# A change to a kernel

A Trainium2 kernel in Tile for eight cores. Each change is traced through the code before it is run; then its result is given, and at the end why.

## The inputs

From the reference program:

~~~python
kernel_name = 'mk_sandwich_d1_jaxref_r8_9ef7e9'
~~~

The reference program's inputs, by name, type and shape, before any split over the cores:

~~~text
L0_attn_x: bfloat16 [16, 512, 128]
L0_attn_w_qkv: bfloat16 [384, 128]
L0_attn_b_qkv: bfloat16 [384]
L0_attn_w_g1: bfloat16 [8, 128]
L0_attn_b_g1: bfloat16 [8]
L0_attn_w_g2: bfloat16 [128, 8]
L0_attn_b_g2: bfloat16 [128]
L0_attn_w_out: bfloat16 [128, 128]
L0_attn_b_out: bfloat16 [128]
L0_attn_ln_g: bfloat16 [128]
L0_attn_ln_b: bfloat16 [128]
L0_ffn_router_w: bfloat16 [8, 128]
L0_ffn_rg: bfloat16 [8, 128, 512]
L0_ffn_ru: bfloat16 [8, 128, 512]
L0_ffn_rd: bfloat16 [8, 512, 128]
L0_ffn_sg: bfloat16 [128, 1024]
L0_ffn_su: bfloat16 [128, 1024]
L0_ffn_sd: bfloat16 [1024, 128]
~~~

## The kernel

This version passes the check below.

~~~python
import math
import numpy as np
import concourse.bass as bass
from concourse import mybir
F32 = mybir.dt.float32
BF = mybir.dt.bfloat16
FH = mybir.dt.float16
ALU = mybir.AluOpType
ACT = mybir.ActivationFunctionType
AX = mybir.AxisListType
ENG = mybir.EngineType
RG = [list(range(8))]
CAP = 1280
SET_LN = "natural_log_exp_and_others"
SET_EXP = "exp_and_others"
SET_SILU = "silu_and_others"
POOL_STEPS = (1, 3, 20, 23, 26)
def input_shard_spec():
    return {"L0_attn_x": (("core_a", "core_b", "hbm"), None, None)}
def _pack(parts):
    off, cols, n = {}, [], 0
    for k, v in parts.items():
        off[k] = (n, v.shape[1])
        n += v.shape[1]
        cols.append(v)
    return np.concatenate(cols, 1).astype(np.float16), off
def _consts():
    q = np.arange(128)
    early = {"ident": np.eye(128)}
    sel = np.zeros((128, 3, 128))
    sel[0, 0] = 1
    sel[2, 1] = 1
    sel[3, 2] = 1
    early["sel"] = sel.reshape(128, 384)
    early["ltm"] = np.tile(np.r_[np.ones(8), np.zeros(8)], (128, 1))
    late = {"hmask": ((q[:, None] // 8) == (q[None, :] // 8)) * 1.0}
    late["L"] = (q[:, None] < q[None, :]) * 1.0
    late["iota"] = np.tile(np.repeat(np.arange(64) + 1, 8), (128, 1))
    return _pack(early), _pack(late)
def kernel(tc, ins, outs):
    nc = tc.nc
    early, late = _consts()
    with (
        tc.sbuf_pool(name="sb", bufs=1) as sb,
        tc.sbuf_pool(name="wk", bufs=4) as wk,
        tc.psum_pool(name="ps", bufs=2) as pp,
        nc.allow_low_precision(reason="small integer counts are exact in fp16"),
    ):
        def ps(tag, shape, dt=F32):
            return pp.tile(shape, dt, tag="ps" + tag, name="ps" + tag)
        def st(shape, dt, name):
            return sb.tile(shape, dt, name=name)
        with tc.manual_schedule(engines={ENG.Activation}):
            env = _attention(tc, ins, st, wk, ps, early, late)
        with tc.manual_schedule(engines={ENG.Activation, ENG.PE}):
            _ffn(tc, ins, outs[0], st, wk, ps, env)
class Env:
    pass
def _attention(tc, ins, st, wk, ps, early, late):
    nc = tc.nc
    V, S, P, T = nc.vector, nc.scalar, nc.gpsimd, nc.tensor
    (earr, eoff), (larr, loff) = early, late
    e_dram = nc.inline_tensor(earr, name="c_early")
    l_dram = nc.inline_tensor(larr, name="c_late")
    pid = V.partition_id()
    env = Env()
    xsrc = ins["L0_attn_x"].rearrange("j (p u g) f -> u (j p) (g f)", p=64, u=2)
    xs = [st([128, 4, 128], BF, f"xs{h}") for h in range(2)]
    for h, eng in enumerate((nc.sync, nc.scalar)):
        eng.dma_start(out=xs[h][:].rearrange("p g f -> p (g f)"), in_=xsrc[h])
    ce = st([128, earr.shape[1]], FH, "ce")
    nc.sync.dma_start(out=ce[:], in_=e_dram[:])
    def load(name, shape, src, eng=nc.sync, dt=BF):
        t = st(shape, dt, name)
        eng.dma_start(out=t[:], in_=src)
        return t
    warm = st([128, 128], FH, "warm")
    P.memset(warm[:], 0.0)
    wqkv = load("wqkv", [128, 3, 128], ins["L0_attn_w_qkv"][:, :].rearrange("(t o) h -> o t h", t=3), nc.scalar)
    brow = st([7, 128], BF, "brow")
    P.dma_start(out=brow[0:3, :], in_=ins["L0_attn_b_qkv"][:].rearrange("(t o) -> t o", t=3))
    for n, k in enumerate(["b_out", "b_g2", "ln_g", "ln_b"]):
        P.dma_start(out=brow[3 + n:4 + n, :], in_=ins["L0_attn_" + k][:].unsqueeze(0))
    wg2 = load("wg2", [128, 8], ins["L0_attn_w_g2"][:, :])
    wg1 = load("wg1", [8, 128], ins["L0_attn_w_g1"][:, :])
    bg1 = load("bg1", [8, 1], ins["L0_attn_b_g1"][:].unsqueeze(1))
    wout = load("wout", [128, 128], ins["L0_attn_w_out"][:, :])
    rw = load("rw", [8, 128], ins["L0_ffn_router_w"][:, :])
    cl = load("cl", [128, larr.shape[1]], l_dram[:], dt=FH)
    env.sg = load("sg", [128, 1024], ins["L0_ffn_sg"][:, :])
    env.su = load("su", [128, 1024], ins["L0_ffn_su"][:, :])
    env.sd = load("sd", [128, 8, 128], ins["L0_ffn_sd"][:, :].rearrange("(p c) f -> p c f", c=8))
    env.rg = load("rg", [128, 8, 512], ins["L0_ffn_rg"][:, :, :].rearrange("e h i -> h e i"))
    env.ru = load("ru", [128, 8, 512], ins["L0_ffn_ru"][:, :, :].rearrange("e h i -> h e i"))
    env.rd = load("rd", [128, 8, 4, 128], ins["L0_ffn_rd"][:, :, :].rearrange("e (p c) f -> p e c f", c=4))
    def C(k):
        if k in eoff:
            o, n = eoff[k]
            return ce[:, o:o + n]
        o, n = loff[k]
        return cl[:, o:o + n]
    env.C = C
    ident = C("ident")
    selc = C("sel").rearrange("p (t q) -> p t q", t=3)
    def cst(val, name, shape=(128, 1), dt=F32):
        t = st(list(shape), dt, name)
        P.memset(t[:], val)
        return t
    epsc = cst(1e-5, "epsc")
    eps2 = cst(float(np.finfo(np.float32).eps), "eps2")
    lnk = cst(-math.log(128.0), "lnk")
    onesb = cst(1.0, "onesb", (128, 2), BF)
    env.epsc, env.eps2 = epsc, eps2
    S.preload_act_table_set(SET_LN)
    def stats(src, name):
        s6 = st([128, 4, 6], F32, name + "_st")
        mv = st([128, 4, 2], F32, name + "_mv")
        for g in range(4):
            V.bn_stats(s6[:, g, :], src(g))
        for g in range(4):
            V.bn_aggr(mv[:, g, :], s6[:, g, :])
        return mv
    def rstd(dst, src, bias, scale=1.0, ebias=None):
        kw = {} if ebias is None else {"bias": ebias}
        S.activation(dst, src, ACT.Ln, bias=bias, scale=scale)
        S.activation(dst, dst, ACT.Exp, scale=-0.5, **kw)
    env.stats, env.rstd = stats, rstd
    mv1, rs1 = [], []
    for h in range(2):
        mv1.append(stats(lambda g: xs[h][:, g, :], f"l1{h}"))
        r = st([128, 4], F32, f"rs1{h}")
        rstd(r[:], mv1[h][:, :, 1], epsc[:])
        rs1.append(r)
    S.preload_act_table_set(SET_EXP)
    identb = st([128, 128], BF, "identb")
    V.tensor_copy(identb[:], ident)
    wT_ps = ps("M", [128, 3, 128], BF)
    for t in (1, 0, 2):
        T.transpose(wT_ps[:, t, :], wqkv[:, t, :], identb[:])
    wT = st([128, 3, 128], BF, "wT")
    V.tensor_copy(wT[:], wT_ps[:])
    xnT = []
    for h in range(2):
        xn = st([128, 4, 128], FH, f"xn{h}")
        tp = ps("G", [128, 4, 128], FH)
        for g in range(4):
            V.tensor_scalar(xn[:, g, :], xs[h][:, g, :], mv1[h][:, g, 0:1], rs1[h][:, g:g + 1], ALU.subtract, ALU.mult)
            T.transpose(tp[:, g, :], xn[:, g, :], ident)
        xt = st([128, 4, 128], FH, f"xnT{h}")
        if h == 0:
            S.copy(xt[:], tp[:])
        else:
            V.tensor_copy(xt[:], tp[:])
        xnT.append(xt)
    mx = st([128, 2, 2], F32, "mx")
    for h in range(2):
        kp = ps("U", [128, 4, 128])
        T.matmul(kp[:], wT[:, 1, :], xnT[h][:], start=True, stop=True)
        V.tensor_reduce(mx[:, :, h], kp[:].rearrange("c g (j t) -> c j g t", j=2), AX.XY, ALU.max)
    nm = st([128, 2], FH, "nm")
    V.tensor_reduce(nm[:], mx[:], AX.X, ALU.max, negate=True)
    nmb = st([128, 2, 64], FH, "nmb")
    V.tensor_copy(nmb[:], nm[:].unsqueeze(2).to_broadcast([128, 2, 64]))
    sm_ps = ps("M", [128, 256], BF)
    T.transpose(sm_ps[0:8, 0:128], wg2[:], identb[:])
    T.transpose(sm_ps[:, 128:136], rw[:], identb[0:8, 0:8])
    T.transpose(sm_ps[:, 136:143], brow[:], identb[0:7, 0:7])
    wg2T = st([8, 128], BF, "wg2T")
    V.tensor_copy(wg2T[:], sm_ps[0:8, 0:128])
    env.rwT = st([128, 8], BF, "rwT")
    V.tensor_copy(env.rwT[:], sm_ps[:, 128:136])
    bcol = st([128, 7], F32, "bcol")
    V.tensor_copy(bcol[:], sm_ps[:, 136:143])
    wg_ps = ps("M", [128, 136])
    T.matmul(wg_ps[:, 0:128], wg1[:], wg2T[:], start=True, stop=True)
    T.matmul(wg_ps[:, 128:129], wg2T[:], bg1[:], start=True, stop=True)
    wgT = st([128, 128], FH, "wgT")
    V.tensor_copy(wgT[:], wg_ps[:, 0:128])
    gbh = st([128, 1], F32, "gbh")
    V.tensor_tensor(gbh[:], wg_ps[:, 128:129], bcol[:, 4:5], ALU.add)
    V.tensor_scalar(gbh[:], gbh[:], 0.5, None, ALU.mult)
    kbs = []
    for h in range(2):
        kb = ps("L", [128, 4, 128])
        for g in range(4):
            T.matmul(kb[:, g, :], xnT[h][:, g, :], wT[:, 1, :], start=(g == 0), stop=False, skip_group_check=True)
        kbs.append(kb)
    th1 = []
    for h in range(2):
        gp = ps("G", [128, 4, 128])
        T.matmul(gp[:], wgT[:], xnT[h][:], start=True, stop=True)
        th = wk.tile([128, 4, 128], FH, name="th")
        S.activation(th[:], gp[:], ACT.Tanh, bias=gbh[:], scale=0.5)
        t1 = st([128, 4, 128], FH, f"th1{h}")
        V.tensor_scalar(t1[:], th[:], 1.0, None, ALU.add)
        th1.append(t1)
    ek = []
    for h in range(2):
        T.matmul(kbs[h][:], nmb[:].rearrange("c j t -> c (j t)"), ident.unsqueeze(1).to_broadcast([128, 4, 128]), start=False, stop=True, skip_group_check=True)
        e = st([128, 4, 128], FH, f"ek{h}")
        S.activation(e[:], kbs[h][:], ACT.Exp)
        ek.append(e)
    v1 = []
    for h in range(2):
        v = st([128, 4, 132], FH, f"v1{h}")
        P.memset(v[:, :, 128:132], 1.0 / 32)
        vp = ps("U", [128, 4, 128])
        for g in range(4):
            T.matmul(vp[:, g, :], xnT[h][:, g, :], wT[:, 2, :], start=True, stop=True)
        V.tensor_copy(v[:, :, 0:128], vp[:])
        v1.append(v)
    qs = []
    for h in range(2):
        qp = ps("G", [128, 4, 128])
        T.matmul(qp[:], brow[:], selc[0:7, 0:1, :].to_broadcast([7, 4, 128]), start=True, stop=False)
        T.matmul(qp[:], wT[:, 0, :], xnT[h][:], start=False, stop=True)
        tq = wk.tile([128, 4, 128], FH, name="tq")
        S.activation(tq[:], qp[:], ACT.Tanh, scale=0.5)
        q = st([128, 4, 128], FH, f"qs{h}")
        V.scalar_tensor_tensor(q[:], tq[:], 1.0, qp[:], ALU.add, ALU.mult)
        qs.append(q)
    S.preload_act_table_set(SET_LN)
    hmask = C("hmask")
    bv_ps = ps("M", [128, 128])
    T.matmul(bv_ps[:], selc[0:7, 1, :], brow[:], start=True, stop=True)
    bvm = st([128, 128], F32, "bvm")
    V.tensor_tensor(bvm[:], bv_ps[:], hmask, ALU.mult)
    bvr = st([128, 1], F32, "bvr")
    V.tensor_reduce(bvr[:], bvm[:], AX.X, ALU.add)
    V.tensor_scalar(bvr[:], bvr[:], 1.0 / 128, None, ALU.mult)
    V.tensor_scalar(bvm[:], bvm[:], bvr[:], 32.0, ALU.subtract, ALU.mult)
    kvc = st([128, 2, 128], FH, "kvc")
    km = st([128, 2, 128], F32, "km")
    kr = st([128, 2], F32, "kr")
    rc = st([128, 2], F32, "rc")
    kv = [ps("U", [128, 132]) for _ in range(2)]
    for g in range(8):
        for j in range(2):
            sl = slice(64 * j, 64 * j + 64)
            T.matmul(kv[j][:, 0:130], ek[g // 4][sl, g % 4, :], v1[g // 4][sl, g % 4, 0:130], start=(g == 0), stop=(g == 7))
    for j in range(2):
        V.reciprocal(rc[:, j:j + 1], kv[j][:, 128:129])
        V.scalar_tensor_tensor(km[:, j, :], kv[j][:, 0:128], rc[:, j:j + 1], hmask, ALU.mult, ALU.mult)
    V.tensor_reduce(kr[:], km[:], AX.X, ALU.add)
    V.tensor_scalar(kr[:], kr[:], 1.0 / 128, None, ALU.mult)
    for j in range(2):
        V.scalar_tensor_tensor(kvc[:, j, :], km[:, j, :], kr[:, j:j + 1], bvm[:], ALU.subtract, ALU.add)
    wo_ps = ps("M", [128, 128], BF)
    T.transpose(wo_ps[:], wout[:], identb[:])
    wo_m = st([128, 1], F32, "wo_m")
    V.tensor_reduce(wo_m[:], wo_ps[:], AX.X, ALU.add)
    V.tensor_scalar(wo_m[:], wo_m[:], 1.0 / 128, None, ALU.mult)
    woc = st([128, 128], F32, "woc")
    V.tensor_scalar(woc[:], wo_ps[:], wo_m[:], None, ALU.subtract)
    W1 = st([128, 128], FH, "W1")
    P.tensor_scalar(W1[:], woc[:], bcol[:, 5:6], None, ALU.mult)
    W2 = st([128, 128], FH, "W2")
    P.tensor_scalar(W2[:], woc[:], bcol[:, 6:7], 0.5, ALU.mult, ALU.mult)
    bm = st([7, 1], F32, "bm")
    V.tensor_reduce(bm[:], brow[:], AX.X, ALU.add)
    V.tensor_scalar(bm[:], bm[:], 1.0 / 128, None, ALU.mult)
    browc = st([7, 128], FH, "browc")
    V.tensor_scalar(browc[:], brow[:], bm[:], None, ALU.subtract)
    Bp = []
    for h in range(2):
        b = ps("L", [128, 4, 128])
        T.matmul(b[:], selc[0:7, 2, :], browc[:].unsqueeze(1).to_broadcast([7, 4, 128]), start=True, stop=False, skip_group_check=True)
        for g in range(4):
            T.matmul(b[:, g, :], th1[h][:, g, :], W2[:], start=False, stop=(g == 3), skip_group_check=True)
        bs = st([128, 4, 128], F32, f"Bs{h}")
        S.copy(bs[:], b[:])
        Bp.append(bs)
    ops, sqs = [], []
    for h in range(2):
        op = ps("G", [128, 4, 128])
        for j in range(2):
            T.matmul(op[:, :, 64 * j:64 * j + 64], kvc[:, j, :], qs[h][:, :, 64 * j:64 * j + 64], start=(j == 0), stop=(j == 1), skip_group_check=True)
        sq = wk.tile([128, 4, 128], BF, name="sq")
        S.activation(sq[:], op[:], ACT.Square)
        ops.append(op)
        sqs.append(sq)
    x1, aa, sss = [], [], []
    for h in range(2):
        vps = ps("M", [128, 4])
        for g in range(4):
            T.matmul(vps[:, g:g + 1], sqs[h][:, g, :], onesb[:, 0:1], start=True, stop=True)
        r0 = st([128, 4], F32, f"r0{h}")
        rstd(r0[:], vps[:], epsc[:], 1.0 / (128 * 4096), lnk[:])
        u = wk.tile([128, 4, 128], FH, name="u")
        V.tensor_tensor(u[:], ops[h][:], th1[h][:], ALU.mult)
        Ap = ps("U", [128, 4, 128])
        for g in range(4):
            T.matmul(Ap[:, g, :], u[:, g, :], W1[:], start=True, stop=True)
        a = st([128, 4, 128], F32, f"a{h}")
        for g in range(4):
            V.scalar_tensor_tensor(a[:, g, :], Ap[:, g, :], r0[:, g:g + 1], Bp[h][:, g, :], ALU.mult, ALU.add)
        aa.append(a)
    for h in range(2):
        ss = st([128, 4], F32, f"ss{h}")
        for g in range(4):
            dump = wk.tile([128, 128], BF, name="dump")
            S.activation(dump[:], aa[h][:, g, :], ACT.Square, accum_out=ss[:, g:g + 1])
        r1 = st([128, 4], F32, f"r1{h}")
        rstd(r1[:], ss[:], epsc[:], 1.0 / 128)
        x = st([128, 4, 128], F32, f"x1{h}")
        for g in range(4):
            V.scalar_tensor_tensor(x[:, g, :], aa[h][:, g, :], r1[:, g:g + 1], xs[h][:, g, :], ALU.mult, ALU.add)
        x1.append(x)
    env.x1 = x1
    lt = st([128, 8], F32, "lt")
    o = eoff["ltm"][0]
    V.tensor_copy(lt[:], ce[:, bass.ds(o + 8 - pid, 8)])
    env.AB = st([128, 8, 128], FH, "AB")
    for d in range(8):
        P.tensor_scalar(env.AB[:, d, :], ident, lt[:, d:d + 1], None, ALU.mult)
    P.tensor_tensor(env.AB[:], env.AB[:], C("L").unsqueeze(1).to_broadcast([128, 8, 128]), ALU.add)
    wps = ps("M", [128, 128])
    for _ in range(60):
        T.matmul(wps[:], warm[:], warm[:], start=True, stop=True)
    return env
def _ffn(tc, ins, out, st, wk, ps, env):
    nc = tc.nc
    V, S, P, T = nc.vector, nc.scalar, nc.gpsimd, nc.tensor
    C, stats, rstd = env.C, env.stats, env.rstd
    ident = C("ident")
    xr = [st([128, 4, 128], F32, f"xr{h}") for h in range(2)]
    with tc.collective(replica_groups=RG, shared_outs=[xr[0][:], xr[1][:]], sems=2) as cc:
        inc = [0, 0]
        for h in range(2):
            inc[h] += cc.remote_dma_broadcast_einops(
                xr[h][:].rearrange("p g f -> p (g f)"), env.x1[h][:].rearrange("p g f -> p (g f)"),
                remote_sem=cc.sems[h], rearrange="R (j i S) f -> S (R j i) f", sizes={"j": 2, "i": 8})
        for h in range(2):
            cc.wait_inc(cc.sems[h], inc[h], acquire=[xr[h][:]])
    rs2 = st([128, 8], F32, "rs2")
    rr = st([128, 8], F32, "rr")
    nb2 = st([128, 8], F32, "nb2")
    mv2, h2, hT = [], [], []
    for h in range(2):
        mv2.append(stats(lambda g: xr[h][:, g, :], f"l2{h}"))
        rstd(rs2[:, 4 * h:4 * h + 4], mv2[h][:, :, 1], env.epsc[:])
    for h in range(2):
        r = rs2[:, 4 * h:4 * h + 4]
        V.scalar_tensor_tensor(nb2[:, 4 * h:4 * h + 4], mv2[h][:, :, 0], -1.0, r, ALU.mult, ALU.mult)
        t = st([128, 4, 128], FH, f"h2{h}")
        tp = ps("M", [128, 4, 128], FH)
        for g in range(4):
            gg = 4 * h + g
            if g < 3:
                V.tensor_scalar(t[:, g, :], xr[h][:, g, :], mv2[h][:, g, 0:1], rs2[:, gg:gg + 1], ALU.subtract, ALU.mult)
            else:
                S.activation(t[:, g, :], xr[h][:, g, :], ACT.Identity, bias=nb2[:, gg:gg + 1], scale=rs2[:, gg:gg + 1])
            T.transpose(tp[:, g, :], t[:, g, :], ident)
        h2.append(t)
        t = st([128, 4, 128], FH, f"hT{h}")
        if h == 0:
            S.copy(t[:], tp[:])
        else:
            V.tensor_copy(t[:], tp[:])
        hT.append(t)
        P.tensor_tensor(rr[:, 4 * h:4 * h + 4], r, r, ALU.mult)
        P.tensor_tensor(rr[:, 4 * h:4 * h + 4], rr[:, 4 * h:4 * h + 4], mv2[h][:, :, 1], ALU.mult)
    rstd(rr[:], rr[:], env.eps2[:])
    S.preload_act_table_set(SET_SILU)
    lp = ps("M", [128, 8, 8])
    for g in range(8):
        T.matmul(lp[:, g, :], hT[g // 4][:, g % 4, :], env.rwT[:], start=True, stop=True)
    sgv = env.sg[:].rearrange("h (m c) -> h c m", c=8)
    suv = env.su[:].rearrange("h (m c) -> h c m", c=8)
    rgv = env.rg[:].rearrange("h e (m c) -> h e c m", c=4)
    ruv = env.ru[:].rearrange("h e (m c) -> h e c m", c=4)
    hs = [st([128, 8, 512], BF, f"hs{h}") for h in range(2)]
    xg = [st([128, 8, 2, 64], FH, f"xg{h}") for h in range(2)]
    hrs, gus = {}, {}
    def gate_up(n):
        if n >= 32:
            return
        gp, up = ps("G", [128, 512]), ps("U", [128, 512])
        gus[n] = gp, up
        h, c = (n % 16) // 8, n % 8
        if n < 16:
            mv = hT[h][:].rearrange("f g q -> f (g q)")
            T.matmul(gp[:], sgv[:, c, :], mv, start=True, stop=True)
            T.matmul(up[:], suv[:, c, :], mv, start=True, stop=True)
        else:
            mv = xg[h][:, c].rearrange("f a s -> f (a s)")
            for o, w in ((gp, rgv), (up, ruv)):
                for k in range(4):
                    T.matmul(o[:, 128 * k:128 * k + 128], w[:, c, k, :], mv, start=True, stop=True)
    def glu(n):
        h, c = (n % 16) // 8, n % 8
        if n < 16:
            dst = hs[h][:, c, :]
        else:
            hrs[n] = wk.tile([128, 4, 128], BF, name="hr")
            dst = hrs[n][:].rearrange("i c s -> i (c s)")
        gp, up = gus.pop(n)
        si = wk.tile([128, 512], BF, name="si")
        S.activation(si[:], gp[:], ACT.Silu)
        if n in POOL_STEPS:
            ub = wk.tile([128, 512], BF, name="ub")
            S.copy(ub[:], up[:])
            P.tensor_tensor(dst, si[:], ub[:], ALU.mult)
        else:
            V.tensor_tensor(dst, si[:], up[:], ALU.mult)
    gate_up(0)
    gate_up(1)
    lg = st([128, 8, 8], F32, "lg")
    V.tensor_copy(lg[:], lp[:])
    m1 = st([128, 8], F32, "m1")
    m2 = st([128, 8], F32, "m2")
    e1 = st([128, 8, 8], F32, "e1")
    l2 = st([128, 8, 8], F32, "l2")
    bc = lambda t: t.unsqueeze(2).to_broadcast([128, 8, 8])
    V.tensor_reduce(m1[:], lg[:], AX.X, ALU.max)
    V.tensor_tensor(e1[:], lg[:], bc(m1[:]), ALU.is_equal)
    V.scalar_tensor_tensor(l2[:], e1[:], -1e30, lg[:], ALU.mult, ALU.add)
    V.tensor_reduce(m2[:], l2[:], AX.X, ALU.max)
    sel = st([128, 4, 2, 8], FH, "sel")
    self_ = sel[:].rearrange("q a t e -> q (a t) e")
    V.tensor_tensor(self_, lg[:], bc(m2[:]), ALU.is_ge)
    rsum = st([128, 8], FH, "rsum")
    V.tensor_reduce(rsum[:], self_.rearrange("q g e -> q e g"), AX.X, ALU.add)
    rall = st([128, 8, 8], FH, "rall")
    with tc.collective(replica_groups=RG, shared_outs=[rall[:]], sems=1) as cc:
        (recv,) = cc.sems
        n = cc.remote_dma_broadcast_einops(rall[:], rsum[:], remote_sem=recv, repeat="R p e -> S p R e")
        cc.wait_inc(recv, n, acquire=[rall[:]])
    dd = st([128, 8], F32, "dd")
    thw = st([128, 8], F32, "thw")
    w2 = st([128, 8], F32, "w2")
    wd = st([128, 8, 8], FH, "wd")
    wa = st([128, 8, 8], F32, "wa")
    pps = ps("M", [128, 4, 2, 8])
    posS = st([128, 8, 8], F32, "posS")
    rk = ps("M", [128, 8, 8])
    posm = st([128, 8, 8], FH, "posm")
    oh = [st([128, 64, 8], FH, f"oh{g}") for g in range(8)]
    ohw = [st([128, 64, 8], FH, f"ohw{g}") for g in range(8)]
    ohts = [st([128, 2, 8, 128], FH, f"oht{h}") for h in range(2)]
    eos = [st([128, 8, 128], BF, f"eo{h}") for h in range(2)]
    racc = st([128, 8, 128], FH, "racc")
    P.memset(racc[:], 0.0)
    fps = [ps("L", [128, 2, 2, 128]) for _ in range(2)]
    eps_ = {}
    def combine_weights():
        P.tensor_tensor(dd[:], m1[:], m2[:], ALU.subtract)
        P.tensor_tensor(dd[:], dd[:], rr[:], ALU.mult)
        S.activation(thw[:], dd[:], ACT.Tanh, scale=0.5)
        P.tensor_scalar(w2[:], thw[:], -0.5, 0.5, ALU.mult, ALU.add)
        P.tensor_tensor(wa[:], self_, bc(w2[:]), ALU.mult)
        P.tensor_tensor(e1[:], e1[:], bc(thw[:]), ALU.mult)
        P.tensor_tensor(wd[:], wa[:], e1[:], ALU.add)
    def slots():
        L = C("L")
        T.matmul(pps[:], L, sel[:, :, 0:1, :].to_broadcast([128, 4, 2, 8]), start=True, stop=False, skip_group_check=True)
        T.matmul(pps[:], L, sel[:, :, 1:2, :].to_broadcast([128, 4, 2, 8]), start=False, stop=False, skip_group_check=True)
        T.matmul(pps[:, :, 1, :], ident, sel[:, :, 0, :], start=False, stop=True, skip_group_check=True)
        V.scalar_tensor_tensor(posS[:], pps[:].rearrange("q a t e -> q (a t) e"), 1.0, self_, ALU.add, ALU.mult)
        for g in range(7):
            T.matmul(rk[:, g + 1:8, :], ident, self_[:, g:g + 1, :].to_broadcast([128, 7 - g, 8]), start=(g == 0), stop=False, skip_group_check=True)
    def ranks():
        for d in range(8):
            T.matmul(rk[:], env.AB[:, d, :], rall[:, d:d + 1, :].to_broadcast([128, 8, 8]), start=False, stop=(d == 7), skip_group_check=True)
        V.scalar_tensor_tensor(posm[:], rk[:], float(CAP), posS[:], ALU.is_lt, ALU.mult)
    def onehot(gs):
        for g in gs:
            V.tensor_tensor(oh[g][:], C("iota").rearrange("q (s e) -> q s e", e=8), posm[:, g:g + 1, :].to_broadcast([128, 64, 8]), ALU.is_equal)
    def weighted(gs):
        for g in gs:
            P.tensor_tensor(ohw[g][:], oh[g][:], wd[:, g:g + 1, :].to_broadcast([128, 64, 8]), ALU.mult)
    def dispatch(a):
        h, a2 = a // 2, a % 2
        xp = ps("M", [128, 64, 8])
        for t in range(2):
            T.matmul(xp[:], h2[h][:, 2 * a2 + t, :], oh[2 * a + t][:], start=(t == 0), stop=(t == 1))
        src = xp[:].rearrange("f s e -> f e s")
        if a2 == 0:
            V.tensor_copy(xg[h][:, :, a2, :], src)
        else:
            S.copy(xg[h][:, :, a2, :], src)
    def transposed(h, t, eh):
        tp = ps("M", [128, 4, 128], FH)
        for e4 in range(4):
            for a2 in range(2):
                T.transpose(tp[64 * a2:64 * a2 + 64, e4, :], ohw[4 * h + 2 * a2 + t][:, :, 4 * eh + e4], ident)
        dst = ohts[h][:, t, 4 * eh:4 * eh + 4, :]
        if eh:
            S.copy(dst, tp[:])
        else:
            V.tensor_copy(dst, tp[:])
    def residual_init():
        rav = racc[:].rearrange("q (h a t) f -> q a h t f", h=2, a=2)
        for a2 in range(2):
            T.matmul(fps[a2][:], ident, rav[:, a2], start=True, stop=False, skip_group_check=True)
    def shared_down(h, g, cs):
        for c in cs:
            T.matmul(fps[g // 2][:, h, g % 2, :], hs[h][:, c, 128 * g:128 * g + 128], env.sd[:, c, :], start=False, stop=False, skip_group_check=True)
    def down(n):
        h, e = (n % 16) // 8, n % 8
        if e % 4 == 0:
            eps_[h] = ps("M", [128, 4, 128])
        ep = eps_[h]
        for c in range(4):
            T.matmul(ep[:, e % 4, :], hrs[n][:, c, :], env.rd[:, e, c, :], start=(c == 0), stop=(c == 3))
        if e % 4 == 3:
            dst = eos[h][:, e - 3:e + 1, :]
            if e == 3:
                S.copy(dst, ep[:])
            else:
                V.tensor_copy(dst, ep[:])
    every = [st([128, 8, 512], BF, f"every{h}") for h in range(2)]
    ov = out[:, :, :].rearrange("b (i s u g) f -> u (b i) s (g f)", i=8, s=8, u=2)
    def combine(h):
        for t in range(2):
            for e in range(8):
                for a2 in range(2):
                    sl = slice(64 * a2, 64 * a2 + 64)
                    T.matmul(fps[a2][:, h, t, :], ohts[h][sl, t, e, :], eos[h][sl, e, :], start=False, stop=(e == 7), skip_group_check=True)
    def finish(h):
        fp = lambda g: fps[g // 2][:, h, g % 2, :]
        mv3 = stats(fp, f"l3{h}")
        rs3 = st([128, 4], F32, f"rs3{h}")
        if h == 0:
            ve = st([128, 4], F32, "ve")
            P.tensor_scalar(ve[:], mv3[:, :, 1], 1e-5, None, ALU.add)
            P.tensor_tensor(rs3[:], ve[:], mhalf[:], ALU.pow)
        else:
            rstd(rs3[:], mv3[:, :, 1], env.epsc[:])
        nb = st([128, 4], F32, f"nb3{h}")
        V.scalar_tensor_tensor(nb[:], mv3[:, :, 0], -1.0, rs3[:], ALU.mult, ALU.mult)
        y = st([128, 4, 128], F32, f"y{h}")
        ob = st([128, 4, 128], BF, f"ob{h}")
        for g in range(4):
            S.activation(y[:, g, :], fp(g), ACT.Identity, bias=nb[:, g:g + 1], scale=rs3[:, g:g + 1])
            V.tensor_tensor(ob[:, g, :], y[:, g, :], xr[h][:, g, :], ALU.add)
        with tc.collective(replica_groups=RG, shared_outs=[every[h][:]], sems=1) as cc:
            (recv,) = cc.sems
            n = cc.remote_dma_broadcast_einops(every[h][:], ob[:].rearrange("p g f -> p (g f)"), remote_sem=recv, repeat="R p f -> S p R f")
            cc.wait_inc(recv, n, acquire=[every[h][:]])
        nc.sync.dma_start(out=ov[h], in_=every[h][:])
    mhalf = st([128, 4], F32, "mhalf")
    P.memset(mhalf[:], -0.5)
    slots()
    for n in range(32):
        glu(n)
        if n == 3:
            combine_weights()
        if n == 4:
            ranks()
            onehot(range(4))
        if n in (5, 6):
            onehot(range(2 * n - 6, 2 * n - 4))
        if n == 6:
            weighted(range(8))
        if n == 8:
            residual_init()
        if n in (7, 8, 10, 11):
            dispatch({7: 0, 8: 1, 10: 2, 11: 3}[n])
        if 8 <= n < 24:
            m = n - 8
            shared_down(m // 8, (m % 8) // 2, range(4 * (m % 2), 4 * (m % 2) + 4))
        if n >= 17:
            down(n - 1)
        if n in (18, 19, 20, 21):
            transposed(0, (n - 18) // 2, n % 2)
        if n in (24, 25, 26, 27):
            transposed(1, (n - 24) // 2, n % 2)
        if n == 26:
            combine(0)
        gate_up(n + 2)
        if n == 27:
            finish(0)
    S.preload_act_table_set(SET_LN)
    down(31)
    combine(1)
    finish(1)
~~~

## The check

Each version is built for the chip and then run in the instruction-level simulator with its race detector on. The run must end, and the outputs must be finite and agree with the reference within bounds. A version can fail by a data race, a semaphore race, a deadlock, NaN or inf, wrong values, a read of memory that it has not written, or a refusal by the build. The simulator fills memory that was never written with NaN and refuses most reads of bytes that still belong to an earlier tile. Tile gives a tile its slot at its first write; tiles of one tag take their slots in the order in which the code first writes them, while other ready work may be reordered; a deadlock over slots is found when the kernel is built.

## Change 1, to the kernel above

~~~diff
--- before.py
+++ after.py
@@ -14,7 +14,8 @@
 SET_LN = "natural_log_exp_and_others"
 SET_EXP = "exp_and_others"
 SET_SILU = "silu_and_others"
-POOL_STEPS = (1, 3, 20, 23, 26)
+POOL_STEPS = (1, 4, 7, 21, 24, 27)
+WARM = (48, 64, 16)
 def input_shard_spec():
     return {"L0_attn_x": (("core_a", "core_b", "hbm"), None, None)}
 def _pack(parts):
@@ -43,11 +44,11 @@
     with (
         tc.sbuf_pool(name="sb", bufs=1) as sb,
         tc.sbuf_pool(name="wk", bufs=4) as wk,
-        tc.psum_pool(name="ps", bufs=2) as pp,
+        tc.psum_pool(name="ps", bufs=1) as pp,
         nc.allow_low_precision(reason="small integer counts are exact in fp16"),
     ):
         def ps(tag, shape, dt=F32):
-            return pp.tile(shape, dt, tag="ps" + tag, name="ps" + tag)
+            return pp.tile(shape, dt, tag="ps" + tag, name="ps" + tag, bufs={"G": 2, "U": 3, "M": 3}[tag])
         def st(shape, dt, name):
             return sb.tile(shape, dt, name=name)
         with tc.manual_schedule(engines={ENG.Activation}):
@@ -76,6 +77,10 @@
         return t
     warm = st([128, 128], FH, "warm")
     P.memset(warm[:], 0.0)
+    env.warm = warm
+    wps = ps("U", [128, 128])
+    for _ in range(WARM[0]):
+        T.matmul(wps[:], warm[:], warm[:], start=True, stop=True)
     wqkv = load("wqkv", [128, 3, 128], ins["L0_attn_w_qkv"][:, :].rearrange("(t o) h -> o t h", t=3), nc.scalar)
     brow = st([7, 128], BF, "brow")
     P.dma_start(out=brow[0:3, :], in_=ins["L0_attn_b_qkv"][:].rearrange("(t o) -> t o", t=3))
@@ -154,7 +159,7 @@
         xnT.append(xt)
     mx = st([128, 2, 2], F32, "mx")
     for h in range(2):
-        kp = ps("U", [128, 4, 128])
+        kp = ps("M", [128, 4, 128])
         T.matmul(kp[:], wT[:, 1, :], xnT[h][:], start=True, stop=True)
         V.tensor_reduce(mx[:, :, h], kp[:].rearrange("c g (j t) -> c j g t", j=2), AX.XY, ALU.max)
     nm = st([128, 2], FH, "nm")
@@ -181,7 +186,7 @@
     V.tensor_scalar(gbh[:], gbh[:], 0.5, None, ALU.mult)
     kbs = []
     for h in range(2):
-        kb = ps("L", [128, 4, 128])
+        kb = ps("U", [128, 4, 128])
         for g in range(4):
             T.matmul(kb[:, g, :], xnT[h][:, g, :], wT[:, 1, :], start=(g == 0), stop=False, skip_group_check=True)
         kbs.append(kb)
@@ -204,7 +209,7 @@
     for h in range(2):
         v = st([128, 4, 132], FH, f"v1{h}")
         P.memset(v[:, :, 128:132], 1.0 / 32)
-        vp = ps("U", [128, 4, 128])
+        vp = ps("M", [128, 4, 128])
         for g in range(4):
             T.matmul(vp[:, g, :], xnT[h][:, g, :], wT[:, 2, :], start=True, stop=True)
         V.tensor_copy(v[:, :, 0:128], vp[:])
@@ -263,7 +268,7 @@
     V.tensor_scalar(browc[:], brow[:], bm[:], None, ALU.subtract)
     Bp = []
     for h in range(2):
-        b = ps("L", [128, 4, 128])
+        b = ps("U", [128, 4, 128])
         T.matmul(b[:], selc[0:7, 2, :], browc[:].unsqueeze(1).to_broadcast([7, 4, 128]), start=True, stop=False, skip_group_check=True)
         for g in range(4):
             T.matmul(b[:, g, :], th1[h][:, g, :], W2[:], start=False, stop=(g == 3), skip_group_check=True)
@@ -314,9 +319,6 @@
     for d in range(8):
         P.tensor_scalar(env.AB[:, d, :], ident, lt[:, d:d + 1], None, ALU.mult)
     P.tensor_tensor(env.AB[:], env.AB[:], C("L").unsqueeze(1).to_broadcast([128, 8, 128]), ALU.add)
-    wps = ps("M", [128, 128])
-    for _ in range(60):
-        T.matmul(wps[:], warm[:], warm[:], start=True, stop=True)
     return env
 def _ffn(tc, ins, out, st, wk, ps, env):
     nc = tc.nc
@@ -332,39 +334,44 @@
                 remote_sem=cc.sems[h], rearrange="R (j i S) f -> S (R j i) f", sizes={"j": 2, "i": 8})
         for h in range(2):
             cc.wait_inc(cc.sems[h], inc[h], acquire=[xr[h][:]])
+    def warm(n):
+        w = ps("U", [128, 128])
+        for _ in range(n):
+            T.matmul(w[:], env.warm[:], env.warm[:], start=True, stop=True)
+    mhalf = st([128, 8], F32, "mhalf")
+    P.memset(mhalf[:], -0.5)
+    def pow_rstd(dst, src, eps, name):
+        n = dst.shape[-1]
+        ve = st([128, n], F32, name)
+        P.tensor_scalar(ve[:], src, eps, None, ALU.add)
+        P.tensor_tensor(dst, ve[:], mhalf[:, 0:n], ALU.pow)
     rs2 = st([128, 8], F32, "rs2")
     rr = st([128, 8], F32, "rr")
-    nb2 = st([128, 8], F32, "nb2")
     mv2, h2, hT = [], [], []
-    for h in range(2):
+    lp = ps("M", [128, 8, 8])
+    warm(WARM[1])
+    def norm(h):
+        r = rs2[:, 4 * h:4 * h + 4]
         mv2.append(stats(lambda g: xr[h][:, g, :], f"l2{h}"))
-        rstd(rs2[:, 4 * h:4 * h + 4], mv2[h][:, :, 1], env.epsc[:])
-    for h in range(2):
-        r = rs2[:, 4 * h:4 * h + 4]
-        V.scalar_tensor_tensor(nb2[:, 4 * h:4 * h + 4], mv2[h][:, :, 0], -1.0, r, ALU.mult, ALU.mult)
+        if h == 0:
+            rstd(r, mv2[h][:, :, 1], env.epsc[:])
+            S.preload_act_table_set(SET_SILU)
+        else:
+            pow_rstd(r, mv2[h][:, :, 1], 1e-5, "ve2")
         t = st([128, 4, 128], FH, f"h2{h}")
         tp = ps("M", [128, 4, 128], FH)
         for g in range(4):
-            gg = 4 * h + g
-            if g < 3:
-                V.tensor_scalar(t[:, g, :], xr[h][:, g, :], mv2[h][:, g, 0:1], rs2[:, gg:gg + 1], ALU.subtract, ALU.mult)
-            else:
-                S.activation(t[:, g, :], xr[h][:, g, :], ACT.Identity, bias=nb2[:, gg:gg + 1], scale=rs2[:, gg:gg + 1])
+            V.tensor_scalar(t[:, g, :], xr[h][:, g, :], mv2[h][:, g, 0:1], rs2[:, 4 * h + g:4 * h + g + 1], ALU.subtract, ALU.mult)
             T.transpose(tp[:, g, :], t[:, g, :], ident)
         h2.append(t)
         t = st([128, 4, 128], FH, f"hT{h}")
-        if h == 0:
-            S.copy(t[:], tp[:])
-        else:
-            V.tensor_copy(t[:], tp[:])
+        V.tensor_copy(t[:], tp[:])
         hT.append(t)
         P.tensor_tensor(rr[:, 4 * h:4 * h + 4], r, r, ALU.mult)
         P.tensor_tensor(rr[:, 4 * h:4 * h + 4], rr[:, 4 * h:4 * h + 4], mv2[h][:, :, 1], ALU.mult)
-    rstd(rr[:], rr[:], env.eps2[:])
-    S.preload_act_table_set(SET_SILU)
-    lp = ps("M", [128, 8, 8])
-    for g in range(8):
-        T.matmul(lp[:, g, :], hT[g // 4][:, g % 4, :], env.rwT[:], start=True, stop=True)
+    def logits(h):
+        for g in range(4):
+            T.matmul(lp[:, 4 * h + g, :], hT[h][:, g, :], env.rwT[:], start=True, stop=True)
     sgv = env.sg[:].rearrange("h (m c) -> h c m", c=8)
     suv = env.su[:].rearrange("h (m c) -> h c m", c=8)
     rgv = env.rg[:].rearrange("h e (m c) -> h e c m", c=4)
@@ -403,8 +410,13 @@
             P.tensor_tensor(dst, si[:], ub[:], ALU.mult)
         else:
             V.tensor_tensor(dst, si[:], up[:], ALU.mult)
-    gate_up(0)
-    gate_up(1)
+    norm(0)
+    for n in range(2):
+        gate_up(n)
+    norm(1)
+    logits(0)
+    logits(1)
+    pow_rstd(rr[:], rr[:], float(np.finfo(np.float32).eps), "verr")
     lg = st([128, 8, 8], F32, "lg")
     V.tensor_copy(lg[:], lp[:])
     m1 = st([128, 8], F32, "m1")
@@ -439,10 +451,8 @@
     ohw = [st([128, 64, 8], FH, f"ohw{g}") for g in range(8)]
     ohts = [st([128, 2, 8, 128], FH, f"oht{h}") for h in range(2)]
     eos = [st([128, 8, 128], BF, f"eo{h}") for h in range(2)]
-    racc = st([128, 8, 128], FH, "racc")
-    P.memset(racc[:], 0.0)
-    fps = [ps("L", [128, 2, 2, 128]) for _ in range(2)]
-    eps_ = {}
+    shs = [st([128, 4, 128], FH, f"shs{h}") for h in range(2)]
+    sps, eps_, fpt = {}, {}, {}
     def combine_weights():
         P.tensor_tensor(dd[:], m1[:], m2[:], ALU.subtract)
         P.tensor_tensor(dd[:], dd[:], rr[:], ALU.mult)
@@ -489,13 +499,13 @@
             S.copy(dst, tp[:])
         else:
             V.tensor_copy(dst, tp[:])
-    def residual_init():
-        rav = racc[:].rearrange("q (h a t) f -> q a h t f", h=2, a=2)
-        for a2 in range(2):
-            T.matmul(fps[a2][:], ident, rav[:, a2], start=True, stop=False, skip_group_check=True)
-    def shared_down(h, g, cs):
-        for c in cs:
-            T.matmul(fps[g // 2][:, h, g % 2, :], hs[h][:, c, 128 * g:128 * g + 128], env.sd[:, c, :], start=False, stop=False, skip_group_check=True)
+    def shared_down(h, g):
+        if g == 0:
+            sps[h] = ps("M", [128, 4, 128])
+        for c in range(8):
+            T.matmul(sps[h][:, g, :], hs[h][:, c, 128 * g:128 * g + 128], env.sd[:, c, :], start=(c == 0), stop=(c == 7))
+        if g == 3:
+            S.copy(shs[h][:], sps[h][:])
     def down(n):
         h, e = (n % 16) // 8, n % 8
         if e % 4 == 0:
@@ -511,20 +521,28 @@
                 V.tensor_copy(dst, ep[:])
     every = [st([128, 8, 512], BF, f"every{h}") for h in range(2)]
     ov = out[:, :, :].rearrange("b (i s u g) f -> u (b i) s (g f)", i=8, s=8, u=2)
-    def combine(h):
-        for t in range(2):
-            for e in range(8):
-                for a2 in range(2):
-                    sl = slice(64 * a2, 64 * a2 + 64)
-                    T.matmul(fps[a2][:, h, t, :], ohts[h][sl, t, e, :], eos[h][sl, e, :], start=False, stop=(e == 7), skip_group_check=True)
+    def combine(h, a2, es):
+        if (h, a2) not in fpt:
+            if h == 0:
+                fpt[0, a2] = fpt[0, 0][0], 2 * a2
+            else:
+                fpt[1, a2] = ps("GU"[a2], [128, 2, 128]), 0
+            T.matmul(fpt[h, a2][0][:, fpt[h, a2][1]:fpt[h, a2][1] + 2, :], ident, shs[h][:, 2 * a2:2 * a2 + 2, :], start=(h == 1 or a2 == 0), stop=False, skip_group_check=True)
+        fp, o = fpt[h, a2]
+        sl = slice(64 * a2, 64 * a2 + 64)
+        for e in es:
+            for t in range(2):
+                T.matmul(fp[:, o + t, :], ohts[h][sl, t, e, :], eos[h][sl, e, :], start=False, stop=(e == 7), skip_group_check=True)
+    def combine_first():
+        f = ps("M", [128, 4, 128])
+        fpt[0, 0] = f, 0
+        T.matmul(f[:, 0:2, :], ident, shs[0][:, 0:2, :], start=True, stop=False, skip_group_check=True)
     def finish(h):
-        fp = lambda g: fps[g // 2][:, h, g % 2, :]
+        fp = lambda g: fpt[h, g // 2][0][:, fpt[h, g // 2][1] + g % 2, :]
         mv3 = stats(fp, f"l3{h}")
         rs3 = st([128, 4], F32, f"rs3{h}")
         if h == 0:
-            ve = st([128, 4], F32, "ve")
-            P.tensor_scalar(ve[:], mv3[:, :, 1], 1e-5, None, ALU.add)
-            P.tensor_tensor(rs3[:], ve[:], mhalf[:], ALU.pow)
+            pow_rstd(rs3[:], mv3[:, :, 1], 1e-5, "ve3")
         else:
             rstd(rs3[:], mv3[:, :, 1], env.epsc[:])
         nb = st([128, 4], F32, f"nb3{h}")
@@ -539,39 +557,38 @@
             n = cc.remote_dma_broadcast_einops(every[h][:], ob[:].rearrange("p g f -> p (g f)"), remote_sem=recv, repeat="R p f -> S p R f")
             cc.wait_inc(recv, n, acquire=[every[h][:]])
         nc.sync.dma_start(out=ov[h], in_=every[h][:])
-    mhalf = st([128, 4], F32, "mhalf")
-    P.memset(mhalf[:], -0.5)
     slots()
     for n in range(32):
         glu(n)
+        gate_up(n + 2)
         if n == 3:
             combine_weights()
         if n == 4:
             ranks()
-            onehot(range(4))
-        if n in (5, 6):
-            onehot(range(2 * n - 6, 2 * n - 4))
-        if n == 6:
-            weighted(range(8))
-        if n == 8:
-            residual_init()
-        if n in (7, 8, 10, 11):
-            dispatch({7: 0, 8: 1, 10: 2, 11: 3}[n])
-        if 8 <= n < 24:
-            m = n - 8
-            shared_down(m // 8, (m % 8) // 2, range(4 * (m % 2), 4 * (m % 2) + 4))
+        if 4 <= n < 12:
+            onehot([n - 4])
+            weighted([n - 4])
+        if n in (7, 9, 12, 14):
+            dispatch({7: 0, 9: 1, 12: 2, 14: 3}[n])
+        if 9 <= n < 13:
+            shared_down(0, n - 9)
+        if 17 <= n < 21:
+            shared_down(1, n - 17)
         if n >= 17:
             down(n - 1)
-        if n in (18, 19, 20, 21):
-            transposed(0, (n - 18) // 2, n % 2)
-        if n in (24, 25, 26, 27):
+        if 19 <= n < 23:
+            transposed(0, (n - 19) // 2, (n - 19) % 2)
+        if 24 <= n < 28:
             transposed(1, (n - 24) // 2, n % 2)
+        if n == 25:
+            combine_first()
+            combine(0, 0, range(8))
         if n == 26:
-            combine(0)
-        gate_up(n + 2)
-        if n == 27:
+            combine(0, 1, range(8))
             finish(0)
     S.preload_act_table_set(SET_LN)
     down(31)
-    combine(1)
+    for es in (range(4), range(4, 8)):
+        for a2 in range(2):
+            combine(1, a2, es)
     finish(1)
~~~

### Trace

1. Hunks in order.
 - `POOL_STEPS` becomes (1, 4, 7, 21, 24, 27); `WARM` is new.
 - The PSUM pool gets `bufs=1`, with `bufs={"G": 2, "U": 3, "M": 3}[tag]` per tile; tag L disappears.
 - Warm matmuls move from the end of `_attention` to its start, on tag U; `env.warm` is added.
 - `kp` and `vp` move from U to M; `kb` and `b` from L to U.
 - `_ffn` gains `warm(n)`, an 8-wide `mhalf` and `pow_rstd`; `norm(h)` and `logits(h)` replace the straight code; `nb2` goes.
 - `gate_up(0)` and `gate_up(1)` now sit between `norm(0)` and `norm(1)`.
 - `racc`, `fps` and `residual_init` go; `shs`, `sps` and `fpt` come.
 - `shared_down` fills an M tile; `combine` takes `(h, a2, es)`; `combine_first` is new; `finish` reads through `fpt`.
 - In the main loop, `gate_up(n + 2)` moves up and the helpers get new step numbers.

2. PSUM space and tag names. 2 + 3 + 3 = 8 slots, each padded to one bank, which matches the 8 banks of 2 KiB. The largest tiles, [128,4,128] and [128,64,8] in F32, are 2048 bytes per partition: one bank. Is any `ps("L")` left, which would raise a KeyError? Its uses were `kb`, `b` and `fps`: two are renamed and one is removed. `ps("GU"[a2], ...)` gives "G" or "U". How `tile` takes `bufs` is not printed; nothing shown contradicts it.

3. Slots in attention.
 - U order: wps, kb0, kb1, kv0, kv1, b0, b1, Ap0, Ap1. wps has no reader and ends with its last matmul. kb0 and kb1 stay open until their Exp, leaving one slot; no other U tile is needed to get there, because `kp` now uses M. kv0 and kv1 need two slots and are read by VectorE; b0 and b1 leave through `S.copy`, which precedes the Squares in the fixed Activation order.
 - M order: wT_ps, kp0, kp1, sm_ps, wg_ps, vp0, vp1, bv_ps, wo_ps, vps0, vps1. Each is evacuated without needing a later M tile.
 - G is unchanged at two slots; op0 and op1 are the last pair. No cycle arises.

4. New names. `env = Env()` stands above `env.warm = warm`, and `P.memset(warm[:], 0.0)` writes the bytes before the matmuls. `mhalf` is set before the first `pow_rstd`. For `rr`, `n` is 8 and `mhalf[:, 0:8]` fits; for `rs2[:, 4:8]` and `rs3`, `n` is 4. The operands lie in SBUF, so GpSimd may take them. `ve2`, `verr` and `ve3` are distinct. `rr` keeps its formula: r*r*var + eps, to the power -0.5.

5. Activation tables. The set at the end of attention is SET_LN. `norm(0)` runs `rstd`, then loads SET_SILU. `norm(1)` and `rr` now avoid Ln and Exp. `finish(0)` uses `pow_rstd` and Identity, and `finish(1)` follows the preload of SET_LN. No Ln runs under SILU.

6. Start of `_ffn`. Does `gate_up(0)` or `gate_up(1)` read `hT[1]` early? For n < 8, `h` is 0, so only `hT[0]` is read, which `norm(0)` wrote. Among the `gate_up` calls, `hT[1]` is first needed by `gate_up(8)`. M tiles are first written as tp0, tp1, lp; lp has its tile() call earlier, but takes a slot only at `logits(0)`. lp is released by the copy to `lg`; then pps and rk take two slots, and rk lives until `ranks()` at n=4. At most three are live.

7. The moved `gate_up(n + 2)`. At n=0, `glu(0)` comes first, so gp0 and up0 get their readers before `gate_up(2)` needs a third G slot. At n=14, `gate_up(16)` reads `xg[0]`: dispatch 0 and 1 wrote it at n=7 and n=9. At n=22, `gate_up(24)` reads `xg[1]`, written at n=12 and n=14. At n=30 it returns at once.

8. Producers of the loop helpers. `onehot([g])` runs at n=g+4, after `ranks()` at n=4. Dispatch 0 needs oh 0 and 1 (n=4, 5); dispatch 1 at n=9 needs 2 and 3 (n=6, 7); dispatch 2 at n=12 needs 4 and 5; dispatch 3 at n=14 needs 6 and 7 (n=10, 11). `weighted` needs `wd`, made at n=3. `shared_down(0, g)` at 9..12 needs `hs[0]`, finished by `glu(7)`; `shared_down(1, g)` at 17..20 needs `hs[1]`, finished by `glu(15)`. All are written first.

9. M slots in the loop.
 - n=9..12: sps[0] and one xp.
 - n=17..20: sps[1], eps_[0], and a transpose tile at 19 and 20, so three.
 - n=25: eps_[1] (`down(24)`), tp, then f: three. At n=26 and 27 the next tp needs the slot of the previous tp, which its copy releases; eps_[1] and f may stay.
 
 Would strict rotation hand tp(26) the slot of eps_[1]? The old loop already kept eps_[0] at n=17 through transposes at 18 and 19 with two slots, so slots come from a free pool. f ends with `finish(0)` at n=26.

10. Accumulation bits. In `shared_down`, each column group g runs c=0 start through c=7 stop before g+1 starts. The Trainium skill's page "PSUM — Partial Sum Buffer" states that a starting matmul clears the bits of the whole bank and keeps the data; finished groups are therefore safe. For f, `combine_first` starts on columns 0:2; `combine(0, 1)` later writes `f[:, 2:4, :]` with start False. Those bits were cleared by that start and no other tile writes the bank, so the write overwrites and then accumulates.

11. Row tiles. Formerly each `a2` had its own bank; now for h=0, slices 0:64 and 64:128 both write f. The same page says matmuls from different row tiles must not hit one bank together. Can they be in flight together? After `combine(0, 0)` at n=25 come, in the fixed PE order, the K=128 matmuls of `gate_up(28)`, `down(25)`, the transposes, and finally the identity matmul into `f[:, 2:4, :]`, which itself uses all 128 rows. Only then do the rows from 64 begin. The skill's TensorE page says matmuls start and complete in program order, and the full-row work occupies both row tiles in between. For h=1, where a2 alternates, the tiles are G and U: separate banks.

12. Values. `fpt[0,1]` is (f, 2), so `finish(0)` reads columns 0, 1, 2, 3 for g=0..3; `fpt[1,a2]` starts at 0 with g%2. Group g = 2*a2 + t matches `shs[h][:, 2*a2 + t]`. `ohts[0]` is complete at n=22 and `eos[0]` at n=24, before n=25; h=1 is complete after `down(31)`. `shs` rounds the shared output to fp16, a small error. SBUF: `racc` frees 2 KiB and `shs` takes 2 KiB.

13. Cross-engine order. `hr` and `si` have four slots; each is consumed within about a step. Pool multiplies at 4, 7, 21, 24 and 27 wait on earlier Silu results and `ub`, never on a later Activation instruction. The collectives keep their own sems and waits.

14. Weighing. No fault follows from the printed lines. The riskiest new access is the sharing of f's bank by two row tiles; the full-row identity matmul into `f[:, 2:4, :]` together with the n=26 work separates them. Next is the M tag with three tiles live at n=25 and 26, which fits its three slots. The forecast is a pass.

Verdict before the run: it passes the check (chance of passing: 79 in 100).

### Result

The version failed with a data race.

~~~text
concourse.bass_interp.WorkerRaceCondition: Worker process crashed during simulation: 1 (exit code 1), 2 (exit code 1), 3 (exit code 1), 4 (exit code 1), 5 (exit code 1), 6 (exit code 1), 7 (exit code 1), 8 (exit code 1)
Worker 1 raised bass_rust.PsumBankConflict: PSUM bank conflict (core 0): PE WRITE(psM_1231) and the earlier PE WRITE(psM_1231) both use PSUM bank 3, partitions 0-31, and nothing orders them: the earlier instruction is PE instruction #1074 and engine PE is only synchronized with PE instructions through #1040. PSUM collision: two Tensor Engine matmuls from different row tiles (stationary operands at SBUF partitions 0 and 64, tiling mode 64x128) write the same PSUM bank quadrant (partitions 0-127 and 0-127) without ordering. The PE array runs different row tiles of one tiling mode concurrently; o [cut]
Prior Instruction I-1248 :  PE Matmult out=[dt.float32@psM_1231_set+128:[[512, 128], [1, 128]]] in=[dt.bfloat16@eo0_723_set+896:[[1024, 64], [1, 128]], dt.float16@oht0_721_set+1920:[[2048, 64], [1, 128]]] start_tensor_calc=False stop_tensor_calc=True tile_size=(64, 128) tile_position=(0, 0) ldweights=False  layer=timed_kernel
Current Instruction I-1278 :  PE Matmult out=[dt.float32@psM_1231_set+256:[[512, 128], [1, 128]]] in=[dt.bfloat16@eo0_723_set+65536:[[1024, 64], [1, 128]], dt.float16@oht0_721_set+131072:[[2048, 64], [1, 128]]] start_tensor_calc=False stop_tensor_calc=False tile_size=(64, 128) tile_position=(64, 0) ldweights=False  layer=timed_kernel
Prior Instruction Traceback:
File "kernel.py", line 57, in kernel
_ffn(tc, ins, outs[0], st, wk, ps, env)
File "kernel.py", line 585, in _ffn
combine(0, 0, range(8))
File "kernel.py", line 535, in combine
T.matmul(fp[:, o + t, :], ohts[h][sl, t, e, :], eos[h][sl, e, :], start=False, stop=(e == 
~~~

## Trying a fix

The message names two PE writes of `psM_1231`, bank 3, from row tiles at partitions 0 and 64. The earlier, I-1248 (+128, `eo0` +896), is the last matmul of `combine(0, 0, range(8))` at n=25: t=1, e=7. The current one, I-1278 (+256), is t=0, e=0 of `combine(0, 1, range(8))` at n=26. The line `fpt[0, a2] = fpt[0, 0][0], 2 * a2` put both slices into `f`. The earlier write is PE #1074, but PE is synchronized only through #1040. The n=26 work and the full-row identity matmul between them give queue order only, contrary to step 11. A repair must give each row tile its own bank, as `kv` and h=1 have. M is full at n=26, while tag U has a third slot beside up27 and up28. The new tile needs its own start.

~~~diff
--- before.py
+++ after.py
@@ -524,9 +524,6 @@
     def combine(h, a2, es):
         if (h, a2) not in fpt:
-            if h == 0:
-                fpt[0, a2] = fpt[0, 0][0], 2 * a2
-            else:
-                fpt[1, a2] = ps("GU"[a2], [128, 2, 128]), 0
-            T.matmul(fpt[h, a2][0][:, fpt[h, a2][1]:fpt[h, a2][1] + 2, :], ident, shs[h][:, 2 * a2:2 * a2 + 2, :], start=(h == 1 or a2 == 0), stop=False, skip_group_check=True)
+            fpt[h, a2] = ps("GU"[a2], [128, 2, 128]), 0
+            T.matmul(fpt[h, a2][0][:], ident, shs[h][:, 2 * a2:2 * a2 + 2, :], start=True, stop=False, skip_group_check=True)
         fp, o = fpt[h, a2]
         sl = slice(64 * a2, 64 * a2 + 64)
~~~

`combine_first` still sets `fpt[0, 0]` in M; (0, 1) now takes U, so the row tiles write different banks. The new risk is a slot cycle. At n=26 U holds up27, up28 and this tile: three slots. `glu(26)` has freed up26, and `finish(0)` reads the tile before `glu(27)` and `gate_up(29)`. `finish` reads offset 0 for columns 0 and 1, as written. A later fault in h=1 may have been hidden, but its banks are already apart. Chance of passing: 86 in 100.

The patched version passed the check.

The pass confirms that separate tiles remove the conflict and that one U tile more at n=26 closes no slot cycle. The patched version was not run on a chip. The patch cures the fault and adds no wait of the second half for the first. The words "must give each row tile its own bank" were too strong: a real wait of the second half for the first would also meet the rule. It gives up the one-bank layout of h=0 and takes the third U slot until `finish(0)` has read it; half of the four-column-group `f` now stays unused.

## Why change 1 failed

The deciding rule is in the message and in the Trainium skill's page "PSUM — Partial Sum Buffer": different row tiles of one tiling mode may not write one bank × quadrant without synchronization by software. Disjoint columns do not help. Before the change, `fps[a2]` kept one bank per row tile.

For a chip the case is unclear: the skill measures error 1004 for such overlapping writes, but 21 other PE instructions lie between these two by the code's order, and whether they suffice is not settled here (not run).

The trace in hindsight. Step 11 went wrong. It found the exact pair, then closed it with "the full-row work occupies both row tiles in between". That full-row matmuls order two row tiles was an inference from matmuls starting and completing in program order. The PSUM page it cited leaves that synchronization to software, and nothing in `combine` makes the second half wait for the first: the identity matmul reads `shs[0]` and the row-64 products read `ohts[0]` and `eos[0]`, all on the same queue. The patched version relies on separate banks instead, as step 11 noted for h=1.

Step 14 ranked the right access as riskiest but rested on the same claim. The U tile that `warm(WARM[1])` takes in `_ffn` is in no step's slot count; it has no reader, and the message does not concern it. The slot counts of step 9 hold on recount as upper bounds (at n=20 the copies of `sps[1]` and `eps_[0]` already stand before the transposes).

To carry over. When a change merges accumulators of matmuls of one tiling mode whose operands start at different partitions (here 0 and 64, half height), check that each row tile keeps its own PSUM bank × quadrant, or that a real wait or an explicit drain makes the second row tile's write follow the first's; the check does not accept queue order with full-height matmuls in between as ordering.
